# A change to a kernel

A Trainium2 kernel in raw Bass. Each change is traced through the code before it is run; then its result is given, and at the end why.

## The inputs

The reference program's inputs, by name, type and shape:

~~~text
x: float32 [16, 128, 256]
ctx_2048: float32 [16, 128, 256]
pos_BxS2: int32 [16, 128]
itok_BxS_4096_4607: int32 [16, 128]
L0_attn_wq: float32 [256, 256]
L0_attn_bq: float32 [256]
L0_attn_wk: float32 [256, 256]
L0_attn_bk: float32 [256]
L0_attn_wv: float32 [256, 256]
L0_attn_bv: float32 [256]
L0_attn_wo: float32 [256, 256]
L0_attn_bo: float32 [256]
L0_xattn_ssm_kernel: float32 [16, 256]
L0_xattn_D: float32 [16]
L0_ffn_gate_w: float32 [8, 256]
L0_ffn_w13: float32 [8, 512, 256]
L0_ffn_w2: float32 [8, 256, 256]
L0_ffn_sw1: float32 [256, 256]
L0_ffn_sw2: float32 [256, 256]
L0_ffn_sw3: float32 [256, 256]
L0_ffn_expert_bias: float32 [8]
L1_attn_Wq: float32 [256, 256]
L1_attn_Wk: float32 [256, 256]
L1_attn_Wv: float32 [256, 256]
L1_attn_Wo: float32 [256, 256]
L1_xattn_Wq: float32 [2048, 256]
L1_xattn_Wk: float32 [512, 256]
L1_xattn_Wv: float32 [512, 256]
L1_xattn_Wo: float32 [256, 2048]
L1_xattn_q_norm_w: float32 [128]
L1_xattn_k_norm_w: float32 [128]
L1_ffn_gate_w: float32 [16, 256]
L1_ffn_expert_gate_up: float32 [16, 352, 256]
L1_ffn_expert_down: float32 [16, 256, 176]
L1_ffn_shared_gate_up: float32 [1408, 256]
L1_ffn_shared_down: float32 [256, 704]
L1_ffn_shared_gate_vec: float32 [1, 256]
~~~

## The kernel

This version passes the check below. Parts that the changes do not touch are left out, as marked.

~~~python
from contextlib import ExitStack
import numpy as np
import concourse.bass as bass
from concourse import mybir
F32 = mybir.dt.float32
BF16 = mybir.dt.bfloat16
I32 = mybir.dt.int32
U32 = mybir.dt.uint32
ALU = mybir.AluOpType
ACT = mybir.ActivationFunctionType
AX = mybir.AxisListType
P = 128
NB = 16
D = 256
KC = D // P
NH = 16
LN_EPS = 1e-5
class Chain:
    def __init__(self, eng, sem, per, first=0):
        self.eng, self.sem, self.per, self.first = eng, sem, per, first
    def start(self, rnd):
        self.base, self.n = self.first + rnd * self.per, 0
    def link(self, ins):
        self.n += 1
        ins.then_inc(self.sem, 1)
        self.eng.wait_ge(self.sem, self.base + self.n)
    def end(self):
        assert self.n == self.per, (self.n, self.per)
# ... lines 29 to 36 left out
def each(eng, body, n=NB):
# ... lines 38 to 50 left out
def count(value):
    return max(value, 0) if isinstance(value, int) else value
def bcast(ap, n):
    return ap.unsqueeze(2).to_broadcast([ap.shape[0], ap.shape[1], n])
# ... lines 55 to 60 left out
    HD = D // NH
    X, ident = g["X"], g["ident"]
# ... lines 63 to 66 left out
        w = {k: sb(k, [P, KC, D]) for k in ("wq", "wk", "wv", "wo")}
# ... lines 68 to 71 left out
        xs = sb("xs", [P, D])
        xT = sb("xT", [P, KC, P])
        qT = sb("qT", [P, KC, P])
# ... lines 75 to 77 left out
        prob = sb("prob", [P, NH, P])
# ... lines 79 to 82 left out
        oT = sb("oT", [P, KC, P])
# ... lines 84 to 86 left out
        ps_s = ps("ps_s", [P, 4, 4, P])
# ... lines 88 to 91 left out
        ps_o = ps("ps_o", [P, 2, D])
        loaded, xs_in = sem("loaded"), sem("xs_in")
        xT_done, xT_in = sem("xT_done"), sem("xT_in")
        qk_done, v_done, q_in, k_in, v_in = sem("qk_done"), sem("v_done"), sem("q_in"), sem("k_in"), sem("v_in")
        s_done, s_read, s_ready, p_ready = sem("s_done"), sem("s_read"), sem("s_ready"), sem("p_ready")
        pT_done, pT_in, pv_done, o_ready = sem("pT_done"), sem("pT_in"), sem("pv_done"), sem("o_ready")
        oT_done, oT_in, y_done, y_read = sem("oT_done"), sem("oT_in"), sem("y_done"), sem("y_read")
        ve_ready, rstd_ready, xn_ready, x_out = sem("ve_ready"), sem("rstd_ready"), sem("xn_ready"), sem("x_out")
        nT_done, nT_in, ones_set = sem("nT_done"), sem("nT_in"), sem("ones_set")
        dfront, dback, fence = sem("dve_front"), sem("dve_back"), sem("fence")
# ... lines 102 to 114 left out
                def row(b):
                    sp.wait_ge(xT_done, b)
                    sp.dma_start(xs[:], X[:, b, :]).then_inc(xs_in, 16)
# ... lines 118 to 138 left out
                        m = nc.tensor.matmul(ps_xv[:, 1, :], xT[:, kc, :], w["wv"][:, kc, :],
                                             start=kc == 0, stop=kc == KC - 1)
# ... lines 141 to 287 left out
                def row(b):
                    pool.wait_ge(ve_ready, b + 1)
                    nc.gpsimd.tensor_tensor(rstd[:, 0:1], ve[:, 0:1], g["mhalf"][:, 0:1], ALU.pow).then_inc(rstd_ready, 1)
                each(pool, row)
def conv_stage(nc, g, ctxT_dram, kern_dram, d_dram):
    H, I = 16, 8
    N = I * I * NB
    X, ident, QT = g["X"], g["ident"], g["QT"]
# ... lines 296 to 312 left out
        kv_ready, y_done, y_read, out_ready = sem("kv_ready"), sem("y_done"), sem("y_read"), sem("out_ready")
        os_in, oT_done, res_in = sem("os_in"), sem("oT_done"), sem("res_in")
        ve_ready, rstd_ready, x_out, chain = sem("ve_ready"), sem("rstd_ready"), sem("x_out"), sem("dve_steps")
        fence = sem("fence")
# ... lines 317 to 343 left out
                def row(b):
                    pool.wait_ge(ve_ready, b + 1)
                    nc.gpsimd.tensor_tensor(rstd[:, 0:1], ve[:, 0:1], g["mhalf"][:, 0:1], ALU.pow).then_inc(rstd_ready, 1)
# ... lines 347 to 363 left out
                def row(b):
                    pe.wait_ge(os_in, b + 1)
                    pe.wait_ge(res_in, b)
                    for c in range(KC):
                        m = nc.tensor.transpose(yT.rearrange("p c i j b -> p (c i j b)")[:, c * P:(c + 1) * P], os_[:, c, :], ident[:])
                    m.then_inc(oT_done, 1)
# ... lines 370 to 373 left out
                def row(b):
                    act.wait_ge(oT_done, b)
                    nc.scalar.copy(os_[:], outT[:, :, :, b]).then_inc(os_in, 1)
# ... lines 377 to 399 left out
                def row(b):
                    cr.start(b)
                    dve.wait_ge(oT_done, b + 1)
                    nc.vector.tensor_tensor(res[:], yT.rearrange("p c i j b -> p (c i j b)")[:, 0:D], X[:, b, :],
                                            ALU.add).then_inc(res_in, 1)
                    dve.wait_ge(res_in, b + 1)
                    layer_norm_stats(nc, cr.link, res[:], stats, mv, ve, fence).then_inc(ve_ready, 1)
                    dve.wait_ge(rstd_ready, b + 1)
                    nc.vector.tensor_scalar(X[:, b, :], res[:], mv[:, 0:1], rstd[:, 0:1], ALU.subtract,
                                            ALU.mult).then_inc(x_out, 1)
                    dve.wait_ge(x_out, b + 1)
# ... lines 411 to 414 left out
    link(nc.vector.tensor_reduce(amax, v, AX.X, ALU.max, apply_absolute_value=True))
# ... lines 416 to 424 left out
def quantise_weights(nc, g, w13_dram, w2_dram, w13q, w2q):
    G, E, BL = 4, 8, 32
    NBL = G * D // BL
    with ExitStack() as ctx:
        sb = lambda n, s, dt=F32: ctx.enter_context(nc.sbuf_tensor(f"wq_{n}", s, dt))
        sem = stage_semaphores(nc, ctx, "wq")
# ... lines 431 to 434 left out
        scale, inv = ([sb(f"{n}{u}", [P, NBL]) for u in range(2)] for n in ("scale", "inv"))
        pt = [ctx.enter_context(nc.psum_tensor(f"wq_pt{u}", [P, 8, P], BF16)) for u in range(2)]
        v_in = [sem(f"v_in{u}") for u in range(2)]
        q_ready, t_done, t_in = sem("q_ready"), sem("t_done"), sem("t_in")
# ... lines 439 to 522 left out
def moe_mx_stage(nc, g, t, w13q, w2q):
    E, K, BL, F = 8, 2, 32, D
    X, ident, ident_b = g["X"], g["ident"], g["ident_b"]
    with ExitStack() as ctx:
        sb = lambda n, s, dt=F32: ctx.enter_context(nc.sbuf_tensor(f"mx_{n}", s, dt))
        sem = stage_semaphores(nc, ctx, "mx")
        ps = lambda n, s, dt=F32: ctx.enter_context(nc.psum_tensor(f"mx_{n}", s, dt))
        gw, sw13, sw2 = sb("gw", [P, KC, E]), sb("sw13", [P, KC, 2 * F]), sb("sw2", [P, F // P, D])
        ebias = sb("ebias", [P, E])
        xs, xT = sb("xs", [P, D]), sb("xT", [P, KC, P])
# ... lines 533 to 553 left out
        S = {n: sem(n) for n in (
            "loaded", "xs_in", "xT_done", "xT_in", "gate_done", "tanh_ready", "route_ready", "sh_done", "shs_ready", "sh_ready",
            "xq_ready", "dg_ready", "xe_done", "xe_in", "shT_done", "shT_in", "h_done", "silu_ready", "hv_ready", "hq_ready",
            "qT_done", "qT_in", "y_done", "y_read", "ve_ready", "rstd_ready", "x_out", "fence", "dve_front", "dve_back",
            "xinv_ready", "xscaled", "xrounded", "hinv_ready", "hscaled", "hrounded", "xv_ready")}
        blocks = lambda a: a.rearrange("p e (n k) -> p (e n) k", k=BL)
        with nc.Block() as block:
# ... lines 561 to 565 left out
                def row(b):
                    sp.wait_ge(S["xT_done"], b)
                    sp.wait_ge(S["xv_ready"], b)
                    sp.dma_start(xs[:], X[:, b, :]).then_inc(S["xs_in"], 16)
                each(sp, row)
            @block.tensor
            def _(pe):
                pe.wait_ge(S["loaded"], 64)
                def front(b):
# ... lines 575 to 587 left out
                def back(b):
# ... lines 589 to 629 left out
            def _(act):
                def front(b):
                    act.wait_ge(S["xT_done"], b + 1)
                    act.wait_ge(S["sh_done"], b)
                    nc.scalar.copy(xT[:], ps_t[:, 0, :].rearrange("p (c s) -> p c s", c=KC)).then_inc(S["xT_in"], 1)
                    act.wait_ge(S["gate_done"], b + 1)
                    act.wait_ge(S["route_ready"], b)
                    nc.scalar.activation(th[:], ps_t[:, 1, 0:E], ACT.Tanh, scale=0.5).then_inc(S["tanh_ready"], 1)
                    act.wait_ge(S["sh_done"], b + 1)
                    act.wait_ge(S["sh_ready"], b)
                    nc.scalar.activation(sl[:], ps_sh[:, 0:F], ACT.Silu).then_inc(S["shs_ready"], 1)
                def back(b):
# ... lines 642 to 658 left out
            def _(dve):
                dve.wait_ge(S["loaded"], 64)
                cf = Chain(dve, S["dve_front"], 17)
                cb = Chain(dve, S["dve_back"], 2 + 2 * 6)
                def front(b):
# ... lines 664 to 668 left out
                    nc.vector.sem_inc(S["fence"], 1)
                    cf.link(nc.vector.max(m8[:], ch8[:]))
                    nc.vector.sem_inc(S["fence"], 1)
# ... lines 672 to 696 left out
                def back(b):
# ... lines 698 to 710 left out
                    nc.vector.tensor_tensor(res[:], ps_qf[:, 1, :], X[:, b, :], ALU.add).then_inc(S["y_read"], 1)
                    dve.wait_ge(S["y_read"], b + 1)
                    layer_norm_stats(nc, cb.link, res[:], stats, mv, ve, S["fence"]).then_inc(S["ve_ready"], 1)
                    dve.wait_ge(S["rstd_ready"], b + 1)
                    nc.vector.tensor_scalar(X[:, b, :], res[:], mv[:, 0:1], rstd[:, 0:1], ALU.subtract,
                                            ALU.mult).then_inc(S["x_out"], 1)
                    dve.wait_ge(S["x_out"], b + 1)
# ... lines 718 to 720 left out
            def _(pool):
                def front(b):
                    pool.wait_ge(S["xv_ready"], b + 1)
                    pool.wait_ge(S["xe_done"], KC * b)
                    for k in range(K):
                        m = nc.gpsimd.tensor_tensor(dg[:, k], ident_b[:, :].unsqueeze(1).to_broadcast([P, E, P]),
                                                    bcast(oh[:, k, :], P), ALU.mult)
                    m.then_inc(S["dg_ready"], 1)
                    pool.wait_ge(S["xinv_ready"], b + 1)
                    nc.gpsimd.tensor_tensor(blocks(xv), blocks(xv), bcast(xinv[:, :], BL), ALU.mult).then_inc(S["xscaled"], 1)
                    pool.wait_ge(S["xrounded"], b + 1)
                    nc.gpsimd.tensor_tensor(blocks(xq), blocks(xv), bcast(xscale[:, :], BL), ALU.mult).then_inc(S["xq_ready"], 1)
                def back(b):
                    for half in range(2):
                        hvh, hqh = blocks(hv[:, 4 * half:4 * half + 4, :]), blocks(hq[:, 4 * half:4 * half + 4, :])
                        pool.wait_ge(S["hinv_ready"], 2 * b + half + 1)
                        nc.gpsimd.tensor_tensor(hvh, hvh, bcast(hinv[:, half], BL), ALU.mult).then_inc(S["hscaled"], 1)
                        pool.wait_ge(S["hrounded"], 2 * b + half + 1)
                        pool.wait_ge(S["qT_done"], count(2 * b + half - 1))
                        nc.gpsimd.tensor_tensor(hqh, hvh, bcast(hscale[:, half], BL), ALU.mult).then_inc(S["hq_ready"], 1)
                    pool.wait_ge(S["ve_ready"], b + 1)
                    nc.gpsimd.tensor_tensor(rstd[:, 0:1], ve[:, 0:1], g["mhalf"][:, 0:1], ALU.pow).then_inc(S["rstd_ready"], 1)
                rounds(pool, front, back)
def rounds2(eng, front, back):
    front(0, 0)
    front(1, 1)
    back(0, 0)
    with eng.Fori(1, NB // 2) as k:
        front(2 * k, 0)
        back(2 * k - 1, 1)
# ... lines 751 to 756 stand in the diff
def rope_tables(nc, g, pos_dram, cos_t, sin_t):
    HF = RHD // 2
    N = NB * 2
    with ExitStack() as ctx:
        sb = lambda n, s, dt=F32: ctx.enter_context(nc.sbuf_tensor(f"rt_{n}", s, dt))
        sem = stage_semaphores(nc, ctx, "rt")
        pos, posf, freq = sb("pos", [P, N], I32), sb("posf", [P, N]), sb("freq", [P, HF])
        ang, turns, arg = sb("ang", [P, N, HF]), sb("turns", [P, N, HF]), sb("arg", [P, N, HF])
        loaded, steps, arg_ready, sin_ready = sem("loaded"), sem("steps"), sem("arg_ready"), sem("sin_ready")
        with nc.Block() as block:
            @block.sync
            def _(sp):
                sp.dma_start(pos[:], pos_dram).then_inc(loaded, 16)
                sp.dma_start(freq[:], g["freq_dram"]).then_inc(loaded, 16)
            @block.vector
            def _(dve):
                dve.wait_ge(loaded, 32)
                ch = Chain(dve, steps, 2 + 2 * 6 + 1)
                ch.start(0)
                ch.link(nc.vector.tensor_copy(posf[:], pos[:]))
                ch.link(nc.vector.tensor_tensor(ang[:], bcast(posf[:, :], HF), freq[:, :].unsqueeze(1).to_broadcast([P, N, HF]), ALU.mult))
                for i, (quarter, shift) in enumerate(((0.0, 0.0), (0.25, np.pi / 2))):
                    ch.link(nc.vector.tensor_scalar(turns[:], ang[:], 1 / (2 * np.pi), quarter, ALU.mult, ALU.add))
                    ch.link(nc.vector.tensor_scalar(turns[:], turns[:], NEAREST, NEAREST, ALU.add, ALU.subtract))
                    dve.wait_ge(sin_ready, i)
                    ch.link(nc.vector.scalar_tensor_tensor(arg[:], turns[:], -TWO_PI[0], ang[:], ALU.mult, ALU.add))
                    ch.link(nc.vector.scalar_tensor_tensor(arg[:], turns[:], -TWO_PI[1], arg[:], ALU.mult, ALU.add))
# ... lines 784 to 794 left out
def cross_stage(nc, g, t, cos_t, sin_t):
    H, KH, HD, HF = 16, 4, RHD, RHD // 2
    REP, NG, NT, NP_ = H // KH, KH, 2, H // 2
    EPS, SCALE = 1e-6, float(np.float32(1.0) / np.sqrt(np.float32(HD)))
    X, ident = g["X"], g["ident"]
    with ExitStack() as ctx:
        sb = lambda n, s, dt=F32: ctx.enter_context(nc.sbuf_tensor(f"x_{n}", s, dt))
        ps = lambda n, s, dt=F32: ctx.enter_context(nc.psum_tensor(f"x_{n}", s, dt))
        two = lambda n, s: [sb(f"{n}{u}", s) for u in range(2)]
        wq, wk, wv, wo = sb("wq", [P, KC, H * HD]), sb("wk", [P, KC, KH * HD]), sb("wv", [P, KC, KH * HD]), sb("wo", [P, H, D])
        nw, ns = sb("nw", [P, 2, HD]), sb("ns", [P, 2, HD])
        xs, xT, cT = sb("xs", [P, D]), sb("xT", [P, KC, P]), sb("cT", [P, KC, P])
        tabs = sb("tabs", [P, 3, 2, HD])
        sqk, sqq = two("sqk", [P, KH, HD]), two("sqq", [P, REP, HD])
        own, other = two("own", [P, REP, HD]), two("other", [P, REP, HD])
        ssk, rk = two("ssk", [P, KH]), two("rk", [P, KH])
        kr = two("kr", [P, KH, HD])
        qr = sb("qr", [P, NG, REP, HD])
        ssq, rq = sb("ssq", [P, H]), sb("rq", [P, H])
        rs = two("rs", [P, H])
        qT, kT, v = two("qT", [P, NG, REP, P]), two("kT", [P, KH, NT, P]), two("v", [P, NT, KH * HD])
        mx, nb, sums, rsum = sb("mx", [P, H]), sb("nb", [P, H]), sb("sums", [P, H]), sb("rsum", [P, H])
        prob = two("prob", [P, 2, NT * P])
        pT = two("pT", [P, NT, REP, P])
        oT = sb("oT", [P, H, P])
        res = sb("res", [P, D])
        stats, mv, ve, rstd = sb("stats", [P, 6]), sb("mv", [P, 2]), sb("ve", [P, 1]), sb("rstd", [P, 1])
        F = [ps(f"F{i}", [P, REP, P]) for i in range(4)]
        ps_s = [ps(f"s{i}", [P, 2, NT * P]) for i in range(2)]
        ps_p = ps("p", [P, NT, 2, P])
        ps_o = ps("o", [P, REP, P])
        QBANK = (2, 3, 0, 1)
        sem = stage_semaphores(nc, ctx, "x")
        S = {n: sem(n) for n in (
# ... lines 829 to 835 stand in the diff
            def _(sp):
                for dst, k in ((wq, "wq"), (wk, "wk"), (wv, "wv"), (wo, "wo")):
                    sp.dma_start(dst[:], t["L1_xattn_" + k]).then_inc(S["loaded"], 16)
                sp.dma_start(nw.rearrange("p a d -> p (a d)"), t["L1_xattn_nw"].to_broadcast([P, 2 * HD])).then_inc(S["loaded"], 16)
                def row(b):
                    sp.wait_ge(S["xT_done"], b)
                    sp.dma_start(xs[:], X[:, b, :]).then_inc(S["xs_in"], 16)
                    sp.wait_ge(S["v_done"], 2 * b)
                    sp.dma_start(cT[:], t["ctxT_rows"][b] if isinstance(b, int) else
                                 t["ctxT_rows"][bass.ds(b, 1)].rearrange("a p c s -> p (a c) s")).then_inc(S["cT_in"], 16)
                each(sp, row)
            @block.tensor
            def _(pe):
                pe.wait_ge(S["loaded"], LOADED)
                def project(bank, x, w):
                    for kc in range(KC):
# ... lines 852 to 977 stand in the diff
                    for lo, hi in ((0, HF), (HF, 0)):
# ... lines 979 to 1025 stand in the diff
                    layer_norm_stats(nc, cb.link, res[:], stats, mv, ve, S["fence"]).then_inc(S["ve_ready"], 1)
                    dve.wait_ge(S["rstd_ready"], b + 1)
                    nc.vector.tensor_scalar(X[:, b, :], res[:], mv[:, 0:1], rstd[:, 0:1], ALU.subtract,
# ... lines 1029 to 1066 stand in the diff
def router(nc, g, gate_dram, cw):
    Q = 4
    X, ident = g["X"], g["ident"]
    with ExitStack() as ctx:
        sb = lambda n, s, dt=F32: ctx.enter_context(nc.sbuf_tensor(f"r_{n}", s, dt))
        sem = stage_semaphores(nc, ctx, "r")
        gw = sb("gw", [P, KC, RE + 1])
        xs, xT = sb("xs", [P, Q, D]), sb("xT", [P, Q, KC, P])
        lg, mx, th = sb("lg", [P, NB, RE]), sb("mx", [P, NB]), sb("th", [P, NB, 1])
        pr, sums = sb("pr", [P, NB, RE]), sb("sums", [P, NB])
        m8, idx, idxf = sb("m8", [P, NB, 8]), sb("idx", [P, NB, 8], U32), sb("idxf", [P, NB, 8])
        oh, chosen = sb("oh", [P, NB, RE]), sb("chosen", [P, NB, RE])
        psx = ctx.enter_context(nc.psum_tensor("r_psx", [P, Q, KC, P], F32))
        psl = ctx.enter_context(nc.psum_tensor("r_psl", [P, NB, RE + 1], F32))
        loaded, xs_in, xT_done, xT_in, l_done = sem("loaded"), sem("xs_in"), sem("xT_done"), sem("xT_in"), sem("l_done")
        lg_ready, exp_ready, steps = sem("lg_ready"), sem("exp_ready"), sem("steps")
        with nc.Block() as block:
            @block.sync
            def _(sp):
                sp.dma_start(gw[:], gate_dram).then_inc(loaded, 16)
                def quad(i):
                    sp.wait_ge(xT_done, i)
                    sp.dma_start(xs[:], X[:, bass.ds(Q * i, Q), :]).then_inc(xs_in, 16)
                each(sp, quad, NB // Q)
            @block.tensor
            def _(pe):
                pe.wait_ge(loaded, 16)
                def quad(i):
                    pe.wait_ge(xs_in, 16 * i + 16)
# ... lines 1096 to 1098 left out
                    m.then_inc(xT_done, 1)
                    pe.wait_ge(xT_in, i + 1)
# ... lines 1101 to 1146 left out
def moe_stage(nc, g, wgu_dram, wd_dram, cw):
    E = RE + SE
# ... lines 1149 to 1151 left out
    NG = NCH // 4
    X, ident = g["X"], g["ident"]
    with ExitStack() as ctx:
        sb = lambda n, s, dt=F32: ctx.enter_context(nc.sbuf_tensor(f"m_{n}", s, dt))
        ps = lambda n, s: ctx.enter_context(nc.psum_tensor(f"m_{n}", s, F32))
        sem = stage_semaphores(nc, ctx, "m")
        wgu, wd = sb("wgu", [P, KC, E, 2 * FI]), sb("wd", [P, NCH, D])
        xs = sb("xs", [P, D])
        xT = [sb(f"xT{u}", [P, KC, P]) for u in range(2)]
# ... lines 1161 to 1171 left out
        S = {n: sem(n) for n in ("xs_in", "xT_done", "xT_in", "h_done", "silu_ready", "h_ready", "hT_done", "hT_in", "y_done",
                                 "y_read", "ve_ready", "rstd_ready", "x_out", "fence", "dve_back")}
        last_of = [min(E - 1, (min(HID, (j + 1) * 4 * P) - 1) // FI) for j in range(NG)]
        with nc.Block() as block:
            @block.sync
            def _(sp):
# ... lines 1178 to 1181 left out
                def row(b):
                    sp.wait_ge(S["xT_done"], b)
                    sp.dma_start(xs[:], X[:, b, :]).then_inc(S["xs_in"], 16)
                each(sp, row)
            @block.tensor
            def _(pe):
                def front(b, u):
                    pe.wait_ge(S["xs_in"], 16 * b + 16)
                    pe.wait_ge(S["xT_in"], b)
                    for c in range(KC):
                        m = nc.tensor.transpose(ps_x[:, c, :], xs[:, c * P:(c + 1) * P], ident[:])
                    m.then_inc(S["xT_done"], 1)
# ... lines 1194 to 1213 left out
                def back(b, u):
# ... lines 1215 to 1235 left out
            def _(act):
                def front(b, u):
                    act.wait_ge(S["xT_done"], b + 1)
                    act.wait_ge(S["h_done"], count(E * (b - 1)))
                    nc.scalar.copy(xT[u][:], ps_x[:]).then_inc(S["xT_in"], 1)
# ... lines 1241 to 1265 left out
                def front(b, u):
                    pass
# ... lines 1268 to 1275 left out
                    nc.vector.tensor_tensor(res[:], ps_y[:], X[:, b, :], ALU.add).then_inc(S["y_read"], 1)
# ... lines 1277 to 1286 left out
                def row(b):
                    pool.wait_ge(S["ve_ready"], b + 1)
                    nc.gpsimd.tensor_tensor(rstd[:, 0:1], ve[:, 0:1], g["mhalf"][:, 0:1], ALU.pow).then_inc(S["rstd_ready"], 1)
                each(pool, row)
def build(nc, t, out):
    with ExitStack() as ctx:
# ... lines 1293 to 1311 left out
        with nc.sbuf_tensor("QT", [P, KC, P, NB], F32) as QT:
# ... lines 1313 to 1317 left out
        if STAGES >= 3:
            with nc.sbuf_tensor("w13q", [P, 8, KC, 2 * D], BF16) as w13q, nc.sbuf_tensor("w2q", [P, 8, KC, D], BF16) as w2q:
# ... lines 1320 to 1323 left out
        if STAGES >= 5:
            with nc.sbuf_tensor("cos_t", [P, NB, 2, RHD // 2], F32) as cos_t, nc.sbuf_tensor("sin_t", [P, NB, 2, RHD // 2], F32) as sin_t:
                rope_tables(nc, g, t["pos"], cos_t, sin_t)
                cross_stage(nc, g, t, cos_t, sin_t)
        if STAGES >= 6:
            with nc.sbuf_tensor("cw", [P, NB, RE + SE], F32) as cw:
# ... lines 1330 to 1391 left out
~~~

## The check

Each version is built for the chip and then run in the instruction-level simulator with its race detector on. The run must end, and the outputs must be finite and agree with the reference within bounds. A version can fail by a data race, a semaphore race, a deadlock, NaN or inf, wrong values, a read of memory that it has not written, or a refusal by the build. The simulator fills memory that was never written with NaN and refuses most reads of bytes that still belong to an earlier tile.

## Change 1, to the kernel above

~~~diff
--- before.py
+++ after.py
@@ -751,6 +751,25 @@
         front(2 * k + 1, 1)
         back(2 * k, 0)
     back(NB - 1, 1)
+def woven(eng, front, ahead, step, last, n=8):
+    def row(b, u, more=True):
+        for i in range(n):
+            if i + 1 < n:
+                ahead(b, u, i + 1)
+            if more:
+                front(b + 1, 1 - u, i)
+            step(b, u, i)
+        if more:
+            ahead(b + 1, 1 - u, 0)
+        last(b, u)
+    for i in range(n):
+        front(0, 0, i)
+    ahead(0, 0, 0)
+    row(0, 0)
+    with eng.Fori(0, NB // 2 - 1) as k:
+        row(2 * k + 1, 1)
+        row(2 * k + 2, 0)
+    row(NB - 1, 1, more=False)
 TWO_PI = (6.28125, 0.0019350051879882812, 3.0199159819304e-07)
 NEAREST = 1.5 * 2.0 ** 23
 RHD = 128
@@ -829,7 +848,7 @@
             "loaded", "xs_in", "cT_in", "xT_done", "xT_in", "k_done", "v_done", "v_in", "q_done", "ksq_ready", "qsq_ready",
             "k_parts", "k_mean", "q_parts", "k_ready", "kT_done", "kT_in", "q_ready", "qT_done", "qT_in", "q_mean", "rq_ready", "rs_ready",
             "tabs_ready", "s_done", "nb_ready", "exp_ready", "p_ready", "pT_done", "pT_in", "pv_done", "oT_in", "y_done", "y_read",
-            "ve_ready", "rstd_ready", "x_out", "fence", "dve_front", "dve_back", "pool_front", "ns_ready", "kadd")}
+            "ve_ready", "rstd_ready", "x_out", "fence", "dve_max", "dve_back", "pool_front", "ns_ready", "kadd")}
         LOADED = 16 * 5
         with nc.Block() as block:
             @block.sync
@@ -852,126 +871,153 @@
                         m = nc.tensor.matmul(F[bank].rearrange("p r d -> p (r d)"), x[:, kc, :], w[:, kc, :],
                                              start=kc == 0, stop=kc == KC - 1)
                     return m
-                def front(b, u):
-                    pe.wait_ge(S["xs_in"], 16 * b + 16)
-                    pe.wait_ge(S["qT_in"], NG * b)
-                    for c in range(KC):
-                        m = nc.tensor.transpose(F[0][:, c, :], xs[:, c * P:(c + 1) * P], ident[:])
-                    m.then_inc(S["xT_done"], 1)
-                    pe.wait_ge(S["xT_in"], b + 1)
-                    pe.wait_ge(S["cT_in"], 16 * b + 16)
-                    project(0, cT, wk).then_inc(S["k_done"], 1)
-                    project(1, xT, wk).then_inc(S["k_done"], 1)
-                    project(2, cT, wv).then_inc(S["v_done"], 1)
-                    project(3, xT, wv).then_inc(S["v_done"], 1)
-                    for j in range(NG):
-                        if j < 2:
+                def keys_transposed(b, i):
+                    pe.wait_ge(S["k_ready"], NT * b + i + 1)
+                    for h in range(KH):
+                        m = nc.tensor.transpose(F[i][:, h, :], kr[i][:, h, :], ident[:])
+                    m.then_inc(S["kT_done"], 1)
+                def queries(j):
+                    project(QBANK[j], xT, wq[:, :, j * REP * HD:(j + 1) * REP * HD]).then_inc(S["q_done"], 1)
+                def queries_transposed(b, j):
+                    pe.wait_ge(S["q_ready"], NG * b + j + 1)
+                    for h in range(REP):
+                        m = nc.tensor.transpose(F[QBANK[j]][:, h, :], qr[:, j, h, :], ident[:])
+                    m.then_inc(S["qT_done"], 1)
+                def front(b, u, i):
+                    if i == 0:
+                        pe.wait_ge(S["xs_in"], 16 * b + 16)
+                        pe.wait_ge(S["qT_in"], NG * b)
+                        for c in range(KC):
+                            m = nc.tensor.transpose(F[0][:, c, :], xs[:, c * P:(c + 1) * P], ident[:])
+                        m.then_inc(S["xT_done"], 1)
+                    if i == 1:
+                        pe.wait_ge(S["xT_in"], b + 1)
+                        pe.wait_ge(S["cT_in"], 16 * b + 16)
+                        project(0, cT, wk).then_inc(S["k_done"], 1)
+                        project(1, xT, wk).then_inc(S["k_done"], 1)
+                    if i == 2:
+                        project(2, cT, wv).then_inc(S["v_done"], 1)
+                        project(3, xT, wv).then_inc(S["v_done"], 1)
+                    if i == 3:
+                        for j in range(2):
                             pe.wait_ge(S["v_in"], NT * b + j + 1)
-                        else:
-                            i = j - 2
-                            pe.wait_ge(S["k_ready"], NT * b + i + 1)
-                            for h in range(KH):
-                                m = nc.tensor.transpose(F[i][:, h, :], kr[i][:, h, :], ident[:])
-                            m.then_inc(S["kT_done"], 1)
-                            pe.wait_ge(S["kT_in"], NT * b + i + 1)
-                        project(QBANK[j], xT, wq[:, :, j * REP * HD:(j + 1) * REP * HD]).then_inc(S["q_done"], 1)
-                    for j in range(NG):
-                        pe.wait_ge(S["q_ready"], NG * b + j + 1)
-                        for h in range(REP):
-                            m = nc.tensor.transpose(F[QBANK[j]][:, h, :], qr[:, j, h, :], ident[:])
-                        m.then_inc(S["qT_done"], 1)
-                def back(b, u):
-                    def scores(i):
-                        if i % 2 == 0:
-                            pe.wait_ge(S["qT_in"], NG * b + i // 2 + 1)
-                        pe.wait_ge(S["exp_ready"], count(NP_ * b + i - 1))
-                        for e in range(2):
-                            h = 2 * i + e
-                            m = nc.tensor.matmul(ps_s[i % 2][:, e, :], qT[u][:, h // REP, h % REP, :],
-                                                 kT[u][:, h // REP].rearrange("p t s -> p (t s)"), start=True, stop=True)
-                        m.then_inc(S["s_done"], 1)
-                    scores(0)
-                    for i in range(NP_):
-                        if i + 1 < NP_:
-                            scores(i + 1)
-                        pe.wait_ge(S["p_ready"], NP_ * b + i + 1)
-                        pe.wait_ge(S["pT_in"], NP_ * b + i)
-                        for e in range(2):
-                            for kt in range(NT):
-                                m = nc.tensor.transpose(ps_p[:, kt, e, :], prob[i % 2][:, e, kt * P:(kt + 1) * P], ident[:])
-                        m.then_inc(S["pT_done"], 1)
-                        if i % 2 == 1:
-                            j = i // 2
-                            pe.wait_ge(S["pT_in"], NP_ * b + i + 1)
-                            pe.wait_ge(S["oT_in"], NG * b + j)
-                            if j == 0:
-                                pe.wait_ge(S["y_read"], b)
-                            for kt in range(NT):
-                                m = nc.tensor.matmul(ps_o.rearrange("p r d -> p (r d)"), v[u][:, kt, j * HD:(j + 1) * HD],
-                                                     pT[j % 2][:, kt].rearrange("p r s -> p (r s)"), start=kt == 0, stop=kt == NT - 1)
-                            m.then_inc(S["pv_done"], 1)
+                            queries(j)
+                    if i == 4:
+                        for t_ in range(NT):
+                            keys_transposed(b, t_)
+                        pe.wait_ge(S["kT_in"], NT * b + 1)
+                        queries(2)
+                    if i == 5:
+                        pe.wait_ge(S["kT_in"], NT * b + 2)
+                        queries(3)
+                        queries_transposed(b, 0)
+                    if i == 6:
+                        queries_transposed(b, 1)
+                        queries_transposed(b, 2)
+                    if i == 7:
+                        queries_transposed(b, 3)
+                def scores(b, u, i):
+                    if i % 2 == 0:
+                        pe.wait_ge(S["qT_in"], NG * b + i // 2 + 1)
+                    pe.wait_ge(S["exp_ready"], count(NP_ * b + i - 1))
+                    for e in range(2):
+                        h = 2 * i + e
+                        m = nc.tensor.matmul(ps_s[i % 2][:, e, :], qT[u][:, h // REP, h % REP, :],
+                                             kT[u][:, h // REP].rearrange("p t s -> p (t s)"), start=True, stop=True)
+                    m.then_inc(S["s_done"], 1)
+                def values(b, u, i):
+                    pe.wait_ge(S["p_ready"], NP_ * b + i + 1)
+                    pe.wait_ge(S["pT_in"], NP_ * b + i)
+                    for e in range(2):
+                        for kt in range(NT):
+                            m = nc.tensor.transpose(ps_p[:, kt, e, :], prob[i % 2][:, e, kt * P:(kt + 1) * P], ident[:])
+                    m.then_inc(S["pT_done"], 1)
+                    if i % 2 == 1:
+                        j = i // 2
+                        pe.wait_ge(S["pT_in"], NP_ * b + i + 1)
+                        pe.wait_ge(S["oT_in"], NG * b + j)
+                        if j == 0:
+                            pe.wait_ge(S["y_read"], b)
+                        for kt in range(NT):
+                            m = nc.tensor.matmul(ps_o.rearrange("p r d -> p (r d)"), v[u][:, kt, j * HD:(j + 1) * HD],
+                                                 pT[j % 2][:, kt].rearrange("p r s -> p (r s)"), start=kt == 0, stop=kt == NT - 1)
+                        m.then_inc(S["pv_done"], 1)
+                def output(b, u):
                     pe.wait_ge(S["oT_in"], NG * b + NG)
                     y = ps_o.rearrange("p r d -> p (r d)")[:, 0:D]
                     for h in range(H):
                         m = nc.tensor.matmul(y, oT[:, h, :], wo[:, h, :], start=h == 0, stop=h == H - 1)
                     m.then_inc(S["y_done"], 1)
-                rounds2(pe, front, back)
+                woven(pe, front, scores, values, output)
             @block.scalar
             def _(act):
-                def front(b, u):
-                    act.wait_ge(S["xT_done"], b + 1)
-                    act.wait_ge(S["q_done"], NG * b)
-                    nc.scalar.copy(xT[:], F[0][:, 0:KC, :]).then_inc(S["xT_in"], 1)
-                    for i in range(NT):
-                        act.wait_ge(S["k_done"], NT * b + i + 1)
-                        act.wait_ge(S["k_parts"], count(NT * b + i - 1))
-                        nc.scalar.activation(sqk[i][:], F[i][:], ACT.Square).then_inc(S["ksq_ready"], 1)
-                    act.wait_ge(S["pv_done"], count(NG * b - NG))
-                    for i in range(NT):
-                        act.wait_ge(S["v_done"], NT * b + i + 1)
-                        nc.scalar.copy(v[u][:, i, :], F[2 + i].rearrange("p r d -> p (r d)")).then_inc(S["v_in"], 1)
-                    for j in range(NG):
-                        if j >= 2:
-                            i = j - 2
-                            act.wait_ge(S["kT_done"], NT * b + i + 1)
-                            nc.scalar.copy(kT[u][:, :, i, :], F[i][:]).then_inc(S["kT_in"], 1)
-                        act.wait_ge(S["q_done"], NG * b + j + 1)
-                        act.wait_ge(S["q_parts"], count(NG * b + j - 1))
-                        nc.scalar.activation(sqq[j % 2][:], F[QBANK[j]][:], ACT.Square).then_inc(S["qsq_ready"], 1)
-                    for j in range(NG):
-                        act.wait_ge(S["qT_done"], NG * b + j + 1)
-                        nc.scalar.copy(qT[u][:, j], F[QBANK[j]][:]).then_inc(S["qT_in"], 1)
-                def back(b, u):
-                    def exps(i):
-                        act.wait_ge(S["nb_ready"], NP_ * b + i + 1)
-                        act.wait_ge(S["pT_done"], count(NP_ * b + i - 1))
-                        for e in range(2):
-                            h = 2 * i + e
-                            m = nc.scalar.activation(prob[i % 2][:, e, :], ps_s[i % 2][:, e, :], ACT.Exp, bias=nb[:, h:h + 1],
-                                                     scale=rs[u][:, h:h + 1], accum_out=sums[:, h:h + 1])
-                        m.then_inc(S["exp_ready"], 1)
-                    exps(0)
-                    for i in range(NP_):
-                        if i + 1 < NP_:
-                            exps(i + 1)
-                        act.wait_ge(S["pT_done"], NP_ * b + i + 1)
-                        if i % 2 == 0:
-                            act.wait_ge(S["pv_done"], count(NG * b + i // 2 - 1))
-                        nc.scalar.copy(pT[i // 2 % 2][:, :, 2 * (i % 2):2 * (i % 2) + 2, :], ps_p[:]).then_inc(S["pT_in"], 1)
-                        if i % 2 == 1:
-                            j = i // 2
-                            act.wait_ge(S["pv_done"], NG * b + j + 1)
-                            if j == 0:
-                                act.wait_ge(S["y_done"], b)
-                            nc.scalar.copy(oT[:, REP * j:REP * (j + 1), :], ps_o[:]).then_inc(S["oT_in"], 1)
-                rounds2(act, front, back)
+                def square_queries(b, j):
+                    act.wait_ge(S["q_done"], NG * b + j + 1)
+                    act.wait_ge(S["q_parts"], count(NG * b + j - 1))
+                    nc.scalar.activation(sqq[j % 2][:], F[QBANK[j]][:], ACT.Square).then_inc(S["qsq_ready"], 1)
+                def take_queries(b, u, j):
+                    act.wait_ge(S["qT_done"], NG * b + j + 1)
+                    nc.scalar.copy(qT[u][:, j], F[QBANK[j]][:]).then_inc(S["qT_in"], 1)
+                def front(b, u, i):
+                    if i == 0:
+                        act.wait_ge(S["xT_done"], b + 1)
+                        act.wait_ge(S["q_done"], NG * b)
+                        nc.scalar.copy(xT[:], F[0][:, 0:KC, :]).then_inc(S["xT_in"], 1)
+                    if i == 1:
+                        for t_ in range(NT):
+                            act.wait_ge(S["k_done"], NT * b + t_ + 1)
+                            act.wait_ge(S["k_parts"], count(NT * b + t_ - 1))
+                            nc.scalar.activation(sqk[t_][:], F[t_][:], ACT.Square).then_inc(S["ksq_ready"], 1)
+                    if i == 2:
+                        act.wait_ge(S["pv_done"], count(NG * b - NG))
+                        for t_ in range(NT):
+                            act.wait_ge(S["v_done"], NT * b + t_ + 1)
+                            nc.scalar.copy(v[u][:, t_, :], F[2 + t_].rearrange("p r d -> p (r d)")).then_inc(S["v_in"], 1)
+                    if i == 3:
+                        square_queries(b, 0)
+                        square_queries(b, 1)
+                    if i == 4:
+                        for t_ in range(NT):
+                            act.wait_ge(S["kT_done"], NT * b + t_ + 1)
+                            nc.scalar.copy(kT[u][:, :, t_, :], F[t_][:]).then_inc(S["kT_in"], 1)
+                        square_queries(b, 2)
+                    if i == 5:
+                        square_queries(b, 3)
+                        take_queries(b, u, 0)
+                    if i == 6:
+                        take_queries(b, u, 1)
+                        take_queries(b, u, 2)
+                    if i == 7:
+                        take_queries(b, u, 3)
+                def exps(b, u, i):
+                    act.wait_ge(S["nb_ready"], NP_ * b + i + 1)
+                    act.wait_ge(S["pT_done"], count(NP_ * b + i - 1))
+                    for e in range(2):
+                        h = 2 * i + e
+                        m = nc.scalar.activation(prob[i % 2][:, e, :], ps_s[i % 2][:, e, :], ACT.Exp, bias=nb[:, h:h + 1],
+                                                 scale=rs[u][:, h:h + 1], accum_out=sums[:, h:h + 1])
+                    m.then_inc(S["exp_ready"], 1)
+                def values(b, u, i):
+                    act.wait_ge(S["pT_done"], NP_ * b + i + 1)
+                    if i % 2 == 0:
+                        act.wait_ge(S["pv_done"], count(NG * b + i // 2 - 1))
+                    nc.scalar.copy(pT[i // 2 % 2][:, :, 2 * (i % 2):2 * (i % 2) + 2, :], ps_p[:]).then_inc(S["pT_in"], 1)
+                    if i % 2 == 1:
+                        j = i // 2
+                        act.wait_ge(S["pv_done"], NG * b + j + 1)
+                        if j == 0:
+                            act.wait_ge(S["y_done"], b)
+                        nc.scalar.copy(oT[:, REP * j:REP * (j + 1), :], ps_o[:]).then_inc(S["oT_in"], 1)
+                def output(b, u):
+                    pass
+                woven(act, front, exps, values, output)
             @block.vector
             def _(dve):
                 dve.wait_ge(S["loaded"], LOADED)
                 nc.vector.tensor_scalar(ns[:, :, 0:HF], nw[:, :, HF:HD], -1.0, None, ALU.mult)
                 nc.vector.tensor_copy(ns[:, :, HF:HD], nw[:, :, 0:HF]).then_inc(S["ns_ready"], 1)
-                cf = Chain(dve, S["dve_front"], NT)
-                cb = Chain(dve, S["dve_back"], 2 + 2 * NP_)
+                cm = Chain(dve, S["dve_max"], NP_)
+                cb = Chain(dve, S["dve_back"], 2 + NP_)
                 def parts(bank, which, own_, other_, ss, sq):
                     nc.vector.tensor_reduce(ss, sq, AX.X, ALU.add)
                     nc.vector.tensor_tensor(own_[:], bank[:], tabs[:, which, 0, :].unsqueeze(1).to_broadcast([P, REP, HD]), ALU.mult)
@@ -979,47 +1025,55 @@
                         m = nc.vector.tensor_tensor(other_[:, :, lo:lo + HF], bank[:, :, hi:hi + HF],
                                                     tabs[:, which, 1, lo:lo + HF].unsqueeze(1).to_broadcast([P, REP, HF]), ALU.mult)
                     return m
-                def front(b, u):
-                    cf.start(b)
-                    dve.wait_ge(S["tabs_ready"], b + 1)
-                    for i in range(NT):
-                        dve.wait_ge(S["ksq_ready"], NT * b + i + 1)
-                        dve.wait_ge(S["q_ready"], NG * b)
-                        dve.wait_ge(S["k_ready"], count(NT * b + i - 1))
-                        parts(F[i], 1 + i, own[i], other[i], ssk[i][:], sqk[i][:]).then_inc(S["k_parts"], 1)
-                        dve.wait_ge(S["k_parts"], NT * b + i + 1)
-                        nc.vector.tensor_scalar(ssk[i][:], ssk[i][:], 1.0 / HD, EPS, ALU.mult, ALU.add).then_inc(S["k_mean"], 1)
-                    for j in range(NG):
-                        dve.wait_ge(S["qsq_ready"], NG * b + j + 1)
-                        if j < 2:
-                            dve.wait_ge(S["k_ready"], NT * b + j + 1)
-                        else:
-                            dve.wait_ge(S["q_ready"], count(NG * b + j - 1))
-                        if j == 0:
-                            dve.wait_ge(S["rq_ready"], b)
-                        parts(F[QBANK[j]], 0, own[j % 2], other[j % 2], ssq[:, REP * j:REP * (j + 1)], sqq[j % 2][:]).then_inc(S["q_parts"], 1)
-                    dve.wait_ge(S["q_parts"], NG * b + NG)
-                    nc.vector.tensor_scalar(ssq[:], ssq[:], 1.0 / HD, EPS, ALU.mult, ALU.add).then_inc(S["q_mean"], 1)
-                    dve.wait_ge(S["rq_ready"], b + 1)
-                    nc.vector.tensor_scalar(rs[u][:], rq[:], SCALE, None, ALU.mult).then_inc(S["rs_ready"], 1)
-                    dve.wait_ge(S["rs_ready"], b + 1)
-                def back(b, u):
-                    cb.start(b)
-                    def row_max(i):
-                        hs = slice(2 * i, 2 * i + 2)
-                        dve.wait_ge(S["s_done"], NP_ * b + i + 1)
-                        cb.link(nc.vector.tensor_reduce(mx[:, hs], ps_s[i % 2][:], AX.X, ALU.max))
-                        nc.vector.scalar_tensor_tensor(nb[:, hs], mx[:, hs], -1.0, rs[u][:, hs], ALU.mult, ALU.mult).then_inc(S["nb_ready"], 1)
-                    row_max(0)
-                    for i in range(NP_):
-                        if i + 1 < NP_:
-                            row_max(i + 1)
-                        dve.wait_ge(S["exp_ready"], NP_ * b + i + 1)
-                        cb.link(nc.vector.reciprocal(rsum[:, 2 * i:2 * i + 2], sums[:, 2 * i:2 * i + 2]))
-                        for e in range(2):
-                            h = 2 * i + e
-                            m = nc.vector.tensor_scalar(prob[i % 2][:, e, :], prob[i % 2][:, e, :], rsum[:, h:h + 1], None, ALU.mult)
-                        m.then_inc(S["p_ready"], 1)
+                def query_parts(b, j):
+                    dve.wait_ge(S["qsq_ready"], NG * b + j + 1)
+                    if j < 2:
+                        dve.wait_ge(S["k_ready"], NT * b + j + 1)
+                    else:
+                        dve.wait_ge(S["q_ready"], count(NG * b + j - 1))
+                    if j == 0:
+                        dve.wait_ge(S["rq_ready"], b)
+                    parts(F[QBANK[j]], 0, own[j % 2], other[j % 2], ssq[:, REP * j:REP * (j + 1)], sqq[j % 2][:]).then_inc(S["q_parts"], 1)
+                def front(b, u, i):
+                    if i == 1:
+                        dve.wait_ge(S["tabs_ready"], b + 1)
+                        for t_ in range(NT):
+                            dve.wait_ge(S["ksq_ready"], NT * b + t_ + 1)
+                            dve.wait_ge(S["q_ready"], NG * b)
+                            dve.wait_ge(S["k_ready"], count(NT * b + t_ - 1))
+                            parts(F[t_], 1 + t_, own[t_], other[t_], ssk[t_][:], sqk[t_][:]).then_inc(S["k_parts"], 1)
+                            dve.wait_ge(S["k_parts"], NT * b + t_ + 1)
+                            nc.vector.tensor_scalar(ssk[t_][:], ssk[t_][:], 1.0 / HD, EPS, ALU.mult, ALU.add).then_inc(S["k_mean"], 1)
+                    if i == 3:
+                        query_parts(b, 0)
+                        query_parts(b, 1)
+                    if i == 4:
+                        query_parts(b, 2)
+                    if i == 5:
+                        query_parts(b, 3)
+                        dve.wait_ge(S["q_parts"], NG * b + NG)
+                        nc.vector.tensor_scalar(ssq[:], ssq[:], 1.0 / HD, EPS, ALU.mult, ALU.add).then_inc(S["q_mean"], 1)
+                    if i == 6:
+                        dve.wait_ge(S["rq_ready"], b + 1)
+                        nc.vector.tensor_scalar(rs[u][:], rq[:], SCALE, None, ALU.mult).then_inc(S["rs_ready"], 1)
+                def row_max(b, u, i):
+                    hs = slice(2 * i, 2 * i + 2)
+                    if i == 0:
+                        cm.start(b)
+                        dve.wait_ge(S["rs_ready"], b + 1)
+                    dve.wait_ge(S["s_done"], NP_ * b + i + 1)
+                    cm.link(nc.vector.tensor_reduce(mx[:, hs], ps_s[i % 2][:], AX.X, ALU.max))
+                    nc.vector.scalar_tensor_tensor(nb[:, hs], mx[:, hs], -1.0, rs[u][:, hs], ALU.mult, ALU.mult).then_inc(S["nb_ready"], 1)
+                def normalise(b, u, i):
+                    if i == 0:
+                        cb.start(b)
+                    dve.wait_ge(S["exp_ready"], NP_ * b + i + 1)
+                    cb.link(nc.vector.reciprocal(rsum[:, 2 * i:2 * i + 2], sums[:, 2 * i:2 * i + 2]))
+                    for e in range(2):
+                        h = 2 * i + e
+                        m = nc.vector.tensor_scalar(prob[i % 2][:, e, :], prob[i % 2][:, e, :], rsum[:, h:h + 1], None, ALU.mult)
+                    m.then_inc(S["p_ready"], 1)
+                def output(b, u):
                     dve.wait_ge(S["y_done"], b + 1)
                     nc.vector.tensor_tensor(res[:], ps_o.rearrange("p r d -> p (r d)")[:, 0:D], X[:, b, :], ALU.add).then_inc(S["y_read"], 1)
                     dve.wait_ge(S["y_read"], b + 1)
@@ -1029,38 +1083,49 @@
                                             ALU.mult).then_inc(S["x_out"], 1)
                     dve.wait_ge(S["x_out"], b + 1)
                     cb.end()
-                rounds2(dve, front, back)
+                woven(dve, front, row_max, normalise, output)
             @block.gpsimd
             def _(pool):
                 cp = Chain(pool, S["pool_front"], NT)
-                def front(b, u):
-                    cp.start(b)
-                    if isinstance(b, int) and b == 0:
+                def add_queries(b, j):
+                    pool.wait_ge(S["q_parts"], NG * b + j + 1)
+                    pool.wait_ge(S["qT_done"], count(NG * (b - 1) + j + 1))
+                    nc.gpsimd.tensor_tensor(qr[:, j], own[j % 2][:], other[j % 2][:], ALU.add).then_inc(S["q_ready"], 1)
+                def front(b, u, i):
+                    if i == 0:
                         pool.wait_ge(S["ns_ready"], 1)
-                    pool.wait_ge(S["q_mean"], b)
-                    for which, (w, tok) in enumerate(((0, 1), (1, 0), (1, 1))):
-                        for k, (weights, table) in enumerate(((nw, cos_t), (ns, sin_t))):
-                            m = nc.gpsimd.tensor_tensor(tabs[:, which, k, :].rearrange("p (a f) -> p a f", a=2),
-                                                        weights[:, w, :].rearrange("p (a f) -> p a f", a=2),
-                                                        table[:, b, tok, :].unsqueeze(1).to_broadcast([P, 2, HF]), ALU.mult)
-                    m.then_inc(S["tabs_ready"], 1)
-                    for i in range(NT):
-                        pool.wait_ge(S["k_mean"], NT * b + i + 1)
-                        pool.wait_ge(S["kT_done"], count(NT * b + i - 1))
-                        nc.gpsimd.tensor_tensor(rk[i][:], ssk[i][:], g["mhalf"][:, 0:1].to_broadcast([P, KH]), ALU.pow)
-                        cp.link(nc.gpsimd.tensor_tensor(kr[i][:], own[i][:], other[i][:], ALU.add))
-                        nc.gpsimd.tensor_tensor(kr[i][:], kr[i][:], bcast(rk[i][:, :], HD), ALU.mult).then_inc(S["k_ready"], 1)
-                    for j in range(NG):
-                        pool.wait_ge(S["q_parts"], NG * b + j + 1)
-                        pool.wait_ge(S["qT_done"], count(NG * (b - 1) + j + 1))
-                        nc.gpsimd.tensor_tensor(qr[:, j], own[j % 2][:], other[j % 2][:], ALU.add).then_inc(S["q_ready"], 1)
-                    pool.wait_ge(S["q_mean"], b + 1)
-                    pool.wait_ge(S["rs_ready"], b)
-                    nc.gpsimd.tensor_tensor(rq[:], ssq[:], g["mhalf"][:, 0:1].to_broadcast([P, H]), ALU.pow).then_inc(S["rq_ready"], 1)
-                def back(b, u):
+                        pool.wait_ge(S["q_mean"], b)
+                        for which, (w, tok) in enumerate(((0, 1), (1, 0), (1, 1))):
+                            for k, (weights, table) in enumerate(((nw, cos_t), (ns, sin_t))):
+                                m = nc.gpsimd.tensor_tensor(tabs[:, which, k, :].rearrange("p (a f) -> p a f", a=2),
+                                                            weights[:, w, :].rearrange("p (a f) -> p a f", a=2),
+                                                            table[:, b, tok, :].unsqueeze(1).to_broadcast([P, 2, HF]), ALU.mult)
+                        m.then_inc(S["tabs_ready"], 1)
+                    if i == 1:
+                        cp.start(b)
+                        for t_ in range(NT):
+                            pool.wait_ge(S["k_mean"], NT * b + t_ + 1)
+                            pool.wait_ge(S["kT_done"], count(NT * b + t_ - 1))
+                            nc.gpsimd.tensor_tensor(rk[t_][:], ssk[t_][:], g["mhalf"][:, 0:1].to_broadcast([P, KH]), ALU.pow)
+                            cp.link(nc.gpsimd.tensor_tensor(kr[t_][:], own[t_][:], other[t_][:], ALU.add))
+                            nc.gpsimd.tensor_tensor(kr[t_][:], kr[t_][:], bcast(rk[t_][:, :], HD), ALU.mult).then_inc(S["k_ready"], 1)
+                        cp.end()
+                    if i == 3:
+                        add_queries(b, 0)
+                        add_queries(b, 1)
+                    if i == 4:
+                        add_queries(b, 2)
+                    if i == 5:
+                        add_queries(b, 3)
+                        pool.wait_ge(S["q_mean"], b + 1)
+                        pool.wait_ge(S["rs_ready"], b)
+                        nc.gpsimd.tensor_tensor(rq[:], ssq[:], g["mhalf"][:, 0:1].to_broadcast([P, H]), ALU.pow).then_inc(S["rq_ready"], 1)
+                def nothing(b, u, i):
+                    pass
+                def output(b, u):
                     pool.wait_ge(S["ve_ready"], b + 1)
                     nc.gpsimd.tensor_tensor(rstd[:, 0:1], ve[:, 0:1], g["mhalf"][:, 0:1], ALU.pow).then_inc(S["rstd_ready"], 1)
-                rounds2(pool, front, back)
+                woven(pool, front, nothing, nothing, output)
 RE, RK = 16, 4
 FI = 176
 SE = 704 // FI
~~~

### Trace

1. Inventory, in diff order.
 - `woven`: new driver. Per row, for i = 0..7: `ahead(b, i+1)`, `front(b+1, i)`, `step(b, i)`; then `ahead(b+1, 0)` and `last(b)`. It runs row 0, then `Fori(0, 7)` with rows 2k+1 and 2k+2, then row 15.
 - Semaphore names: `dve_front` becomes `dve_max`.
 - PE: the front is cut into 8 pieces over F[0..3]; `scores` writes ps_s, `values` writes ps_p and ps_o, `output` writes ps_o.
 - ACT: same cut; xT, sqk, v, sqq, kT, qT, then `exps` (prob, sums), pT, oT.
 - DVE: chain `cf` is replaced by `cm` (per 8, `dve_max`), and `cb` goes from 2 + 16 to 2 + 8. `parts`, `row_max` (mx, nb), `normalise` (rsum, prob), `output`.
 - Pool: tabs, rk, kr, qr and rq in pieces; `cp.end()` is added.

2. Does PE/ACT/DVE interleaving deadlock in row 0? PE: scores(0,0), scores(0,1) (`exp_ready` >= 0), front(1,0), values(0,0), which waits `p_ready` >= 1. DVE: row_max(0,0), row_max(0,1) (`s_done` >= 2, already issued), then normalise(0,0), which needs `exp_ready` >= 1. ACT issued exps(0,0) before its row, and exps(0,1) needs `nb_ready` >= 2, which DVE supplies. ACT front(1,0) needs `xT_done` >= 2, issued by PE before values(0,0). SP row 1 needs only `xT_done` >= 1 and `v_done` >= 2. This advances.

3. A middle piece, i = 4. PE: scores(b,5) needs `exp_ready` >= 8b+4; then both key transposes, and the wait `kT_in` >= 2(b+1)+1. ACT reaches its front(b+1,4) after exps(b,5), which needs `nb_ready` >= 8b+6 from a DVE row_max ordered before DVE's front, and `pT_done` >= 8b+4 from PE values(b,3). No cycle. At i = 5, `queries_transposed(b+1, 0)` needs `q_ready` from Pool's i = 3 piece, which has been reached.

4. F banks. front(b+1,0) overwrites F[0] after `qT_in` >= 4(b+1), so all four query copies of row b are finished. The key transposes into F[0]/F[1] wait for `k_ready`, which follows `k_mean`, hence DVE's reads and ACT's squares. `queries(2)` into F[0] waits for the first kT copy and `queries(3)` into F[1] for the second. F[2]/F[3] take queries after `v_in`. Every bank change has a completion wait.

5. Row boundary. scores(b+1,0) waits `exp_ready` >= 8(b+1)-1 = 8b+7, so exps(b,6), last reader of ps_s[0], has completed. exps(b+1,0) waits `pT_done` >= 8b+7, covering prob[0]. It rewrites sums[0:2]; the reciprocal on them was awaited by `cb.link` before row_max(b+1,0) raised `nb_ready`. values(b+1,1) writes ps_o after `y_read` >= b+1. v[u] for b+1 waits `pv_done` >= 4b, which covers row b-1. These hold.

6. Chain counts. `cb`: 8 reciprocals plus two links of `layer_norm_stats` make 10; the old 2 + 16 had one more link per pair for the maxima, so the stats' share is still 2. It starts at normalise(b,0) and ends in `output(b)`, both inside the same row. `cp` starts and ends inside piece 1, with NT = 2 links. `cm` has 8 links per row, matching per = 8, but its start lies elsewhere.

7. Where is `cm.start(b)` traced relative to its links? `if i == 0: cm.start(b)` is executed by `ahead(b+1, 1-u, 0)` at the end of the preceding row. `self.base` is Python state: `self.base, self.n = self.first + rnd * self.per, 0`. Before the `Fori`, row(0, 0) ends with row_max(1,1,0): base = 1*8 = 8, a plain integer, and n becomes 1.

8. Now the loop body is traced once. Its first row is row(2k+1, 1), whose first call is row_max(2k+1, 1, 1). No start has happened inside the body, so base is still the integer 8. The links i = 1..7 emit `wait_ge(dve_max, 10)` to `wait_ge(dve_max, 16)` as constants. The next start, row_max(2k+2, 0, 0), is traced in the body with the right expression 8(2k+2), so row 2k+2 is sound, as is row_max(2k+3, 1, 0) from base 8(2k+3).

9. Values by hand. k = 0, b = 1: `dve_max` is 9 after link 0; link 1 raises it to 10 and waits for 10: correct. k = 1, b = 3: the semaphore stands at 25 after row_max(3,0). row_max(3,1) raises it to 26 when `tensor_reduce(mx[:, 2:4], ...)` completes, yet the wait is for 10, already met. The correct value is 8*3+2 = 26.

10. Does anything else hold back the read? The next instruction is `scalar_tensor_tensor(nb[:, hs], mx[:, hs], -1.0, rs[u][:, hs], ...)`, reading the mx just written. Between them there is only the stale wait; `s_done` was awaited before the reduce. The Trainium skill's Vector engine page states that the DRAIN does not make a same-engine read-after-write safe, and that a semaphore or an intervening DVE op removes the stale read. Nothing orders the pair, so mx is raced in rows 3, 5, ..., 13.

11. After the loop, row(15, 1) uses the base left by tracing, 8(2k+3), an expression of the loop variable outside its loop. If the register reads 6 the value is 120 and right; if 7, it is 136, and link 1 waits for 138 with at most 128 increments, a hang. What the variable yields there is not shown. It comes after the race in time, unless the build objects to it.

12. Remaining: rs[u] in front(b+1,6) overwrites row b-1's buffer, whose exps were awaited by DVE's normalise. Pool rewrites tabs for b+1 after `q_mean` >= b+1. Both close.

13. Weighing: the interleave and banks hold, while the `cm` base frozen at 8 in the loop makes seven waits per odd row void from b = 3 on, on every schedule. The post-loop base may hang, but later. The forecast is a data race on mx between DVE's reduce and the read that follows it.

Verdict before the run: it fails with a data race (chance of passing: 4 in 100).

### Result

The version failed with a data race.

~~~text
RaceCondition: Single-core race (core 0)
READ(x_mx) without proper synchronization with prior op WRITE(x_mx) which is DVE instruction #1994, but this READ is only synchronized with DVE instructions through #1993.
Prior Instruction I-4782 : DVE TensorReduce wait:S[x_s_done]>=R[DVE_tmp_4779] out=[dt.float32@x_mx_set+2:[[16, 128], [1, 2]]] in=[dt.float32@x_s1_set:[[512, 128], [256, 2], [1, 256]]] op=AluOpType.max axis=AxisListType.X  update:S[x_dve_max]++1
Current Instruction I-4784 : DVE TensorScalarPtr wait:S[x_dve_max]>=10 out=[dt.float32@x_nb_set+2:[[16, 128], [1, 2]]] in=[dt.float32@x_mx_set+2:[[16, 128], [1, 2]], -1, dt.float32@x_rs1_set+2:[[16, 128], [1, 2]]] op0=AluOpType.mult reverse0=False op1=AluOpType.mult reverse1=False apply_transpose=False is_tensor_scalar_addr=False is_scalar_tensor_tensor=True is_tensor_tensor_scan=False negate_second_output=False  update:S[x_nb_ready]++1
~~~

## Trying a fix

Steps 7 to 9 found this: I-4784 waits `x_dve_max` >= 10, the constant from the integer base 8, although I-4782 (DVE #1994) wrote `x_mx` behind a register-valued `x_s_done` wait. Each `row_max` must supply its own base and link number.

~~~diff
--- before.py
+++ after.py
@@ -1059,6 +1059,7 @@
                 def row_max(b, u, i):
                     hs = slice(2 * i, 2 * i + 2)
+                    cm.start(b)
+                    cm.n = i
                     if i == 0:
-                        cm.start(b)
                         dve.wait_ge(S["rs_ready"], b + 1)
                     dve.wait_ge(S["s_done"], NP_ * b + i + 1)
~~~

Every link now waits for 8 * b + i + 1 from its own row's `b`, inside the loop and in row 15, where the base is the integer 120; that also removes the expression left over after the loop. `cb` and `cp` start and finish within one row or piece. The remaining risk is a bank, buffer or wait cycle in rows the first run never reached; the recounted waits close, so a pass is likely. Chance of passing: 88 in 100.

The patched version passed the check.

The run confirms that the race on `x_mx` is gone and that the interleave finishes in the simulator with right values; it was not run on a chip. The patch cures the fault: the same eight waits per row stay, each now with its own row's threshold, so no order beyond the intended is added and no overlap is given up. `cb` and `cp` start in the row or piece of their links, so they need no such mend.

## Why change 1 failed

The rule comes from the code (a `Chain` base is frozen when the loop body is traced) and from the Trainium skill's Vector engine page, where DRAIN does not make a same-engine read-after-write safe. Before the change, `cb.start(b)` opened every `back`, in the same trace as its links. A chip can read a stale maximum too. How far outputs move was not run; a softmax shift largely cancels unless it overflows or underflows.

The trace in hindsight. The forecast was right. Steps 7 to 10 decided it, and they hold. The race report bears them out in the threshold, the slice and both instructions; that the row is 3 is likely, since the report names the pair and not the row.

Step 11 left open what the loop variable yields after the loop; the recount gives base 120 for a register of 6, and a wait for 138 against 128 increments for 7. Neither run settles it. The patched version lacks that doubt: after the loop, row 15 uses integers, at most 8*15+8 = 128. The bank, buffer and deadlock closures of steps 2 to 5 and 12 agree with the patched version, which keeps that interleave and passed.

To carry over. When software pipelining moves a helper's start call into an earlier row than its links, check whether its Python state crosses the edge of a loop body traced once. Work out the emitted wait threshold for the second trip, not just the first.
